# A change to a kernel

A Trainium2 kernel in raw Bass for eight cores. Each change is traced through the code before it is run; then its result is given, and at the end why.

## The inputs

From the reference program:

~~~python
kernel_name = 'mk_conv_preact_d2_conv_nchw256_b1e158'
_drawn_inputs = setup_inputs
def setup_inputs(seed: int = 0):
    np.random.seed(seed)
    _w = jnp.asarray
    def _rec_inputs():
        import jax
        import jax.numpy as jnp
        _gk = jax.random.key(seed)
        x = -0.000125 + 0.9999 * jax.random.normal(jax.random.fold_in(_gk, 1), (8, 256, 128, 128), jnp.float32)
        return x
    x = _rec_inputs()
    def _L0_conv_setup():
        import jax, jax.numpy as jnp
        import numpy as np
        HEADS = 4
        DIM_HEAD = 32
        EPS = 1e-05
        key = jax.random.key(seed)
        ks = jax.random.split(key, 4)
        B, dim, H, W = (8, 256, 128, 128)
        hidden = HEADS * DIM_HEAD
        x = jax.random.normal(ks[0], (B, dim, H, W), dtype=jnp.float32)
        qkv_w = jax.random.normal(ks[1], (3 * hidden, dim), dtype=jnp.float32) * (1.0 / np.sqrt(dim))
        conv_w = jax.random.normal(ks[2], (dim, hidden), dtype=jnp.float32) * (1.0 / np.sqrt(hidden))
        conv_b = jax.random.normal(ks[3], (dim,), dtype=jnp.float32) * 0.01
        gamma = jnp.ones((dim,), dtype=jnp.float32)
        beta = jnp.zeros((dim,), dtype=jnp.float32)
        return {'x': x, 'qkv_w': qkv_w, 'conv_w': conv_w, 'conv_b': conv_b, 'gamma': gamma, 'beta': beta}
    _L0_conv_all = _L0_conv_setup()
    _L0_conv_in = {k: v for k, v in _L0_conv_all.items() if k in ('qkv_w', 'conv_w', 'conv_b', 'gamma', 'beta', )}
    del _L0_conv_all
    def _L1_conv_setup():
        import jax, jax.numpy as jnp
        import numpy as np
        key = jax.random.key(seed)
        k1, k2, k3, k4 = jax.random.split(key, 4)
        B, C, O, H, W = (32, 256, 256, 56, 56)
        HID = max(C // 16, 8)
        x = jax.random.normal(k1, (B, C, H, W), dtype=jnp.float32)
        w_conv = jax.random.normal(k2, (O, C, 1, 1), dtype=jnp.float32) / np.sqrt(C)
        w_se1 = jax.random.normal(k3, (HID, C), dtype=jnp.float32) / np.sqrt(C)
        w_se_out = jax.random.normal(k4, (O * C, HID), dtype=jnp.float32) / np.sqrt(HID)
        return {'x': x, 'w_conv': w_conv, 'w_se1': w_se1, 'w_se_out': w_se_out}
    _L1_conv_all = _L1_conv_setup()
    _L1_conv_in = {k: v for k, v in _L1_conv_all.items() if k in ('w_conv', 'w_se1', 'w_se_out', )}
    del _L1_conv_all
    return {
        "x": x,
        "L0_conv_qkv_w": _L0_conv_in["qkv_w"],
        "L0_conv_conv_w": _L0_conv_in["conv_w"],
        "L0_conv_conv_b": _L0_conv_in["conv_b"],
        "L0_conv_gamma": _L0_conv_in["gamma"],
        "L0_conv_beta": _L0_conv_in["beta"],
        "L1_conv_w_conv": _L1_conv_in["w_conv"],
        "L1_conv_w_se1": _L1_conv_in["w_se1"],
        "L1_conv_w_se_out": _L1_conv_in["w_se_out"],
    }
def setup_inputs(seed=0):
    import zlib
    import numpy as np
    out = dict(_drawn_inputs(seed))
    spreads = {'L0_conv_gamma': (1.0, 0.6), 'L0_conv_beta': (0.0, 0.1)}
    factors = {'L0_conv_qkv_w': 8.0, 'L0_conv_conv_w': 8.0, 'L0_conv_conv_b': 8.0}
    for name, (base, spread) in spreads.items():
        noise = np.random.default_rng([zlib.crc32(name.encode()), seed]).standard_normal(out[name].shape)
        drawn = base * np.exp(spread * noise) if base else spread * noise
        out[name] = jnp.asarray(drawn.astype(out[name].dtype))
    for name, factor in factors.items():
        out[name] = (out[name] * factor).astype(out[name].dtype)
    return out
~~~

## The kernel

This version passes the check below. Parts that the changes do not touch are left out, as marked.

~~~python
import concourse.bass as bass
from concourse import mybir
from contextlib import ExitStack
F32 = mybir.dt.float32
F32R = mybir.dt.float32r
ALU = mybir.AluOpType
ACT = mybir.ActivationFunctionType
AXX = mybir.AxisListType.X
P = 128
HEADS, DH = 4, 32
HID = HEADS * DH
GC = 8
T = 512
NT = T // P
EPS = 1e-5
BIG = 3.0e38
PARTS = ((0, 0), (0, 1), (1, 0))
TERMS_PE = 8
def block_program(nc, x, x_tok, qkv_t, conv_t, vecs_in, w1_t, se1_t, se_w, out):
    NCH = x.shape[0]
    NH = x.shape[2]
    N = NCH * T
    C = NH * P
    J = se1_t.shape[2]
    S1C = C + 2
    TERMS_DVE = J - TERMS_PE
    PAIRS = NCH // 2
    pieces = [(c, 2) for c in range(0, NCH - 8, 2)] + [(c, 1) for c in range(NCH - 8, NCH - 1)]
    q_dram = nc.dram_tensor("q_dram", (NCH, P, T), F32, kind="Internal").ap()
    se_dram = nc.dram_tensor("se_dram", (P, J, C), F32, kind="Internal").ap()
    ctx = ExitStack()
    with ctx:
        def sb(name, shape, dtype=F32):
            return ctx.enter_context(nc.sbuf_tensor(name, shape, dtype))
        def sem(name):
            return ctx.enter_context(nc.semaphore(name))
        x_sb = sb("x_sb", [P, NCH, NH, T])
# ... lines 38 to 43 left out
        WB = wT[:, :, 0:C]
        wqk = sb("wqk", [P, 2, NH, 2 * HID], F32R)
        MThl = wqk[:, :, :, :].rearrange("p s h o -> p (s h o)")[:, 0:2 * C].rearrange("p (s c) -> p s c", s=2)
# ... lines 47 to 50 left out
        work = sb("work", [P, 8 * T])
# ... lines 52 to 56 left out
        e_hl = sb("e_hl", [P, NT, 2, P], F32R)
        WS = e_hl[:, :, :, :].rearrange("p t s c -> p (t s c)").rearrange("p (s h o) -> p s h o", s=2, h=NH)
        xhl = sb("xhl", [P, 2, 2, NH, T], F32R)
        qhl = sb("qhl", [P, 2, 2 * T], F32R)
        qhl_tok = qhl[:, :, :].rearrange("p u (t s c) -> p u t s c", t=NT, s=2)
        x1_first = qhl[:, :, :].rearrange("p u n -> p (u n)").rearrange("p (s h n) -> p s h n", s=2, h=NH)
        xt = sb("xt", [P, 2, NT * C])
        xt_v = xt[:, :, :].rearrange("p u (t c) -> p u t c", t=NT)
        xt_hl = sb("xt_hl", [P, NT, S1C + C], F32R)
        ql = [xt[:, :, :].rearrange("p u c -> p (u c)")[:, n * T:(n + 1) * T] for n in range(4)]
        qm = sb("qm", [P, NT * HEADS])
        qsum = sb("qsum", [P, NT * HEADS])
        negk = sb("negk", [P, 1])
        negmax = sb("negmax", [P, 2])
        alpha = sb("alpha", [P, 2])
        acc = sb("acc", [P, S1C])
# ... lines 73 to 77 left out
        MT = sb("MT", [P, C])
# ... lines 79 to 89 left out
        qs = bn_rest[:, 0:NCH]
        qinv = bn_rest[:, NCH:NCH + 2 * NT * HEADS].rearrange("p (u a) -> p u a", u=2)
        hid = convT[:, 0:4 * J].rearrange("p (s j) -> p s j", s=4)
        se1R = convT[:, 4 * J:(4 + NH) * J].rearrange("p (h j) -> p h j", h=NH)
        sq = convT[:, (4 + NH) * J:(4 + NH) * J + NH * PAIRS].rearrange("p (h c) -> p h c", h=NH)
        xt_flat = xt_hl[:, :, :].rearrange("p t c -> p (t c)")
        q_parts = [WS[:, :, :, :].rearrange("p s h o -> p s (h o)")]
        q_parts += [qhl[:, u, :].rearrange("p (s n) -> p s n", s=2) for u in range(2)]
        q_parts += [xt_flat[:, 0:2 * T].rearrange("p (s n) -> p s n", s=2)]
        NQB = len(q_parts)
        scratch = xt_flat[:, 2 * T:4 * T].rearrange("p (c n) -> p c n", c=2)
        se_sb = [xhl[:, :, :, :, :].rearrange("p u s h n -> p (u s h n)").bitcast(F32).rearrange("p (j o) -> p j o", j=J),
                 work[:, :].rearrange("p (j o) -> p j o", j=J)]
        diag = [xt[:, :, :].rearrange("p u c -> p (u c)")[:, n * P:(n + 1) * P] for n in range(TERMS_PE)]
        PS = ctx.enter_context(nc.psum_tensor("PS", [P, 8, T], F32))
        ps_k = [PS[:, 0, :], PS[:, 7, :]]
        ps_qc, ps_qt, ps_eT, ps_qT = PS[:, 1, :], PS[:, 2, :], PS[:, 3, :], PS[:, 4, :]
        ps_S, ps_gram = PS[:, 5, 0:S1C], PS[:, 6, 0:2 * HID]
        ring = [PS[:, 0, :], PS[:, 7, :], PS[:, 1, :], PS[:, 2, :]]
        ps_sT, ps_ctx = [PS[:, 3, 0:P], PS[:, 2, 0:P]], PS[:, 3, C:C + P]
        ps_mt, ps_gm = PS[:, 5, 0:C], PS[:, 3, 0:C]
        ps_wb = [PS[:, 5, 0:C], PS[:, 6, 0:C]]
        ps_gmean, ps_gvar, ps_const = (PS[:, 4, n:n + NH] for n in (0, 8, 16))
        ps_hid = PS[:, 4, 32:32 + J]
        ps_ymean, ps_yvar = PS[:, 4, 64:64 + NH], PS[:, 4, 72:72 + NH]
# ... lines 115 to 118 left out
        se_bounced, se_in = sem("se_bounced"), [sem(f"se_in{h}") for h in range(NH)]
# ... lines 120 to 127 left out
        eT_ps, eh_ready, el_ready, S_ps, acc_done = (sem(n) for n in ("eT_ps", "eh_ready", "el_ready", "S_ps", "acc_done"))
        xth_ready, xtl_ready = sem("xth_ready"), sem("xtl_ready")
        qc_ps, qc_sb, qt_ps, q_shift = (sem(n) for n in ("qc_ps", "qc_sb", "qt_ps", "q_shift"))
        q_exp, q_inv, qn_ready, qh_ready, ql_ready = (sem(n) for n in ("q_exp", "q_inv", "qn_ready", "qh_ready", "ql_ready"))
        qT_ps, qT_sb, gram_ps = sem("qT_ps"), sem("qT_sb"), sem("gram_ps")
        q_st = [sem(f"q_st{u}") for u in range(2)]
        sT_ps, sT_act, sT_dve, ctx_ps, ctxm_ready, mt_ps = (
            sem(n) for n in ("sT_ps", "sT_act", "sT_dve", "ctx_ps", "ctxm_ready", "mt_ps"))
        mth_ready, mtl_ready, mt_ready = (sem(n) for n in ("mth_ready", "mtl_ready", "mt_ready"))
        gram_ready, mu_ready, gm_ps, ymean_ps, pz_ready, yvar_ps, yvar_ready, ydev_ready = (
            sem(n) for n in ("gram_ready", "mu_ready", "gm_ps", "ymean_ps", "pz_ready", "yvar_ps", "yvar_ready", "ydev_ready"))
        q_in = [sem(f"q_in{n}") for n in range(4)]
        mixh_dve, mixh_act, mixl_ready = sem("mixh_dve"), sem("mixh_act"), sem("mixl_ready")
        ring_full, ring_used, sq_done = sem("ring_full"), sem("ring_used"), sem("sq_done")
        mean1_ready, gmean1_ps, var1_ready, gvar1_ps, gvar1_ready, dev1_ready = (
            sem(n) for n in ("mean1_ready", "gmean1_ps", "var1_ready", "gvar1_ps", "gvar1_ready", "dev1_ready"))
        se1r_ready, hidden_ps, hidden_exp, hid_ready = (sem(n) for n in ("se1r_ready", "hidden_ps", "hidden_exp", "hid_ready"))
        diag_ready, wb_step, wb_ps, wb_ready, wsh_ready, ws_ready, const_ps = (
            sem(n) for n in ("diag_ready", "wb_step", "wb_ps", "wb_ready", "wsh_ready", "ws_ready", "const_ps"))
        x1h_ready, x1l_pool, x1l_dve, x1_used = (sem(n) for n in ("x1h_ready", "x1l_pool", "x1l_dve", "x1_used"))
        stored = sem("stored")
        SE_PIECES = 4
        SE_IN = 16 * SE_PIECES
        MIXED = NH * NCH
        block = ctx.enter_context(nc.Block())
        def mix_high_ready(engine, n):
            engine.wait_ge(q_in[n % 4], 16 * (n // 4 + 1))
            if n >= NQB:
                engine.wait_ge(ring_full, NH * (n - NQB + 1))
            elif n in (1, 2):
                engine.wait_ge(gram_ps, NCH - 2 + n)
            else:
                engine.wait_ge(S_ps, NCH)
        @block.sync
        def _(sp):
            for n, (c, size) in enumerate(pieces):
                sp.dma_start(x_sb[:, c:c + size, :, :].rearrange("p c h n -> p c (h n)"),
                             x[c:c + size].rearrange("c p h n -> p c (h n)")).then_inc(x_in[n], 16)
                if n == 1:
                    sp.dma_start(wT[:, :, :], qkv_t).then_inc(wqk_in, 16)
            for h in range(NH):
                sp.dma_start(x_sb[:, NCH - 1, h, :], x[NCH - 1, :, h, :]).then_inc(x_last[h], 16)
            def load_tokens(g):
                u = g % 2
                if g >= 2:
                    sp.wait_ge(xtl_ready, g - 1)
                sp.dma_start(xt_v[:, u, :, :], x_tok[g]).then_inc(xt_in[u], 16)
            def spill(g):
                sp.wait_ge(qT_sb, g + 1)
                sp.dma_start(q_dram[g], qT[:, g % 2, :]).then_inc(q_st[g % 2], 16)
            def load_queries(n):
                if n >= 4:
                    sp.wait_ge(mixl_ready, n - 3)
                sp.dma_start(ql[n % 4], q_dram[n]).then_inc(q_in[n % 4], 16)
            for g in range(2):
                load_tokens(g)
            sp.dma_start(convT[:, :], conv_t).then_inc(wc_in, 16)
            sp.dma_start(vecs[:, :, :], vecs_in).then_inc(vec_in, 16)
            sp.dma_start(w1T[:, :, :], w1_t).then_inc(w1_in, 16)
            sp.dma_start(se1T[:, :, :], se1_t).then_inc(se1_in, 16)
            sp.dma_start(se_dram, se_w[0]).then_inc(se_bounced, 16)
            for g in range(NCH):
                if g >= 1:
                    spill(g - 1)
                if g + 2 < NCH:
                    load_tokens(g + 2)
            for u in range(2):
                sp.wait_ge(q_st[u], 16 * (NCH // 2 - 1))
            sp.wait_ge(xtl_ready, NCH - 1)
            for n in range(2):
                load_queries(n)
            sp.wait_ge(xtl_ready, NCH)
            for n in range(2, 4):
                load_queries(n)
            spill(NCH - 1)
            for u in range(2):
                sp.wait_ge(q_st[u], 16 * (NCH // 2))
            sp.wait_ge(gram_ps, NCH)
            sp.wait_ge(se_bounced, 16)
            for n in range(4, NCH):
                load_queries(n)
                k, rest = divmod(n - 6, 3)
                if rest == 0 and 0 <= k < NH * SE_PIECES:
                    h, k = divmod(k, SE_PIECES)
                    js = slice(k * (J // SE_PIECES), (k + 1) * (J // SE_PIECES))
                    sp.dma_start(se_sb[h][:, js, :], (se_dram, se_w[1])[h][:, js, :]).then_inc(se_in[h], 16)
            for n in range(NCH):
                if n < NCH - 1:
                    sp.wait_ge(ring_used, MIXED + NH * (n + 1))
                    sp.dma_start(out[n], x_sb[:, n, :, :]).then_inc(stored, 16)
                else:
                    for h in range(NH):
                        sp.wait_ge(ring_used, MIXED + NH * n + h + 1)
                        sp.dma_start(out[n, :, h, :], x_sb[:, n, h, :]).then_inc(stored, 16)
            sp.wait_ge(stored, 16 * (NCH - 1 + NH))
        @block.gpsimd
        def _(pool):
            gp = nc.gpsimd
            steps = [0]
            def step(ins):
                steps[0] += 1
                ins.then_inc(pool_step, 1)
                pool.wait_ge(pool_step, steps[0])
            step(gp.memset(ident[:, :], 0.0))
            step(gp.affine_select(out=ident[:, :], in_=ident[:, :], compare_op=ALU.not_equal, fill=1.0,
# ... lines 233 to 242 left out
            pool.sem_inc(consts, 1)
            pool.wait_ge(xgvar_ready, 1)
            gp.tensor_tensor(RR, S1, powers[:, :], ALU.pow).then_inc(xdev_ready, 1)
            def low_tokens(g):
                pool.wait_ge(xth_ready, g + 1)
                gp.tensor_tensor(xt_hl[:, :, S1C:S1C + C], xt_v[:, g % 2, :, :], xt_hl[:, :, 0:C].bitcast(F32),
                                 ALU.subtract).then_inc(xtl_ready, 1)
            low_tokens(0)
            for g in range(NCH):
                u = g % 2
                pool.wait_ge(q_inv, g + 1)
                q4 = q_sb[:, u, :, :].rearrange("p (t e) d -> p t e d", e=HEADS)
                gp.tensor_tensor(q4, q4, qinv[:, u, :].rearrange("p (t e) -> p t e", e=HEADS)[:, :, :, None]
                                 .to_broadcast([P, NT, HEADS, DH]), ALU.mult).then_inc(qn_ready, 1)
                if g + 1 < NCH:
                    low_tokens(g + 1)
                if g == NCH - 1:
                    break
                pool.wait_ge(qh_ready, g + 1)
                gp.tensor_tensor(qhl_tok[:, u, :, 1, :], q_tok[:, u, :, :], qhl_tok[:, u, :, 0, :].bitcast(F32),
                                 ALU.subtract).then_inc(ql_ready, 1)
            def mix_low(n):
                pool.wait_ge((mixh_dve, mixh_act)[n % 2], n // 2 + 1)
                gp.tensor_tensor(q_parts[n % NQB][:, 1, :], ql[n % 4], q_parts[n % NQB][:, 0, :].bitcast(F32),
                                 ALU.subtract).then_inc(mixl_ready, 1)
            for n in range(2):
                mix_low(n)
            pool.wait_ge(yvar_ready, 1)
            gp.tensor_tensor(RS, VB, powers[:, :], ALU.pow).then_inc(ydev_ready, 1)
            for n in range(2, NCH):
                mix_low(n)
            def low(n, h):
                pool.wait_ge(x1h_ready, NH * n + h + 1)
                dst = x1_first if n == 0 else xhl[:, n % 2, :, :, :]
                gp.tensor_tensor(dst[:, 1, h, :], x_sb[:, n, h, :], dst[:, 0, h, :].bitcast(F32),
                                 ALU.subtract).then_inc(x1l_pool, 1)
            pool.wait_ge(gvar1_ready, 1)
            gp.tensor_tensor(R1, S1, powers[:, :], ALU.pow).then_inc(dev1_ready, 1)
            for h in range(NH):
                low(0, h)
# ... lines 283 to 285 left out
        def _(act):
# ... lines 287 to 291 left out
            def high(g):
                if g >= 2:
                    act.wait_ge(qc_ps, g - 1)
                sc.activation(xhl[:, g % 2, 0, :, :], x_sb[:, g, :, :], ACT.Copy).then_inc(xh_ready, 1)
            act.wait_ge(x_in[0], 16)
            for g in range(2):
                high(g)
            act.wait_ge(xdev_ready, 1)
            for w in (1, 0):
                cols = slice(w * HID, (w + 1) * HID)
                for h in range(NH):
                    sc.activation(wqk[:, 0, h, cols], wT[:, h, cols], ACT.Copy, scale=RR[:, h:h + 1]).then_inc(wh_ready, 1)
            def exp_k(g):
                u = g % 2
                act.wait_ge(negmax_ready, g + 1)
                if g >= 2:
                    act.wait_ge(eT_ps, g - 1)
                sc.activation(e_k[:, u, :], ps_k[u], ACT.Exp, bias=negmax[:, u:u + 1]).then_inc(ek_ready, 1)
                if g >= 2:
                    act.wait_ge(acc_done, g - 1)
                sc.activation(alpha[:, u:u + 1], negmax[:, 1 - u:2 - u], ACT.Exp, scale=-1.0,
                              bias=negmax[:, u:u + 1]).then_inc(alpha_ready, 1)
            def copy_eT(g):
                act.wait_ge(eT_ps, g + 1)
                if g >= 1:
                    act.wait_ge(S_ps, g)
                sc.activation(e_hl[:, :, 0, :], ps_eT.rearrange("p (t c) -> p t c", t=NT), ACT.Copy).then_inc(eh_ready, 1)
            def high_tokens(g):
                act.wait_ge(xt_in[g % 2], 16 * (g // 2 + 1))
                if g >= 1:
                    act.wait_ge(S_ps, g)
                sc.activation(xt_hl[:, :, 0:C], xt_v[:, g % 2, :, :], ACT.Copy).then_inc(xth_ready, 1)
            def copy_qc(g):
                act.wait_ge(qc_ps, g + 1)
                if g >= 2:
                    act.wait_ge(qt_ps, g - 1)
                sc.activation(qc[:, g % 2, :], ps_qc, ACT.Identity, bias=qbias[:, 0:1]).then_inc(qc_sb, 1)
            def exp_q(g):
                act.wait_ge(q_shift, g + 1)
                sc.activation(q_sb[:, g % 2, :, :], q_sb[:, g % 2, :, :], ACT.Exp).then_inc(q_exp, 1)
            def high_q(g):
                act.wait_ge(qn_ready, g + 1)
                if g >= 2:
                    act.wait_ge(gram_ps, g - 1)
                sc.activation(qhl_tok[:, g % 2, :, 0, :], q_tok[:, g % 2, :, :], ACT.Copy).then_inc(qh_ready, 1)
            def copy_qT(g):
                act.wait_ge(qT_ps, g + 1)
                if g >= 2:
                    act.wait_ge(q_st[g % 2], 16 * (g // 2))
                sc.activation(qT[:, g % 2, :], ps_qT, ACT.Copy, accum_out=qs[:, g:g + 1]).then_inc(qT_sb, 1)
            high_tokens(0)
            act.wait_ge(qbias_ps, 1)
            sc.activation(qbias[:, :], ps_qbias, ACT.Copy).then_inc(qbias_ready, 1)
            for g in range(NCH + 1):
                if g >= 1:
# ... lines 347 to 358 left out
                if 1 <= g < NCH:
                    high_tokens(g)
                if g + 2 < NCH:
                    high(g + 2)
            act.wait_ge(vbias_ps, 1)
            sc.activation(vbias[:, :], ps_vbias, ACT.Copy).then_inc(vbias_ready, 1)
            high_q(NCH - 1)
            copy_qT(NCH - 1)
            act.wait_ge(sT_ps, 1)
            sc.activation(sT[:, 0, :], ps_sT[0], ACT.Copy, scale=RR[:, 0:1]).then_inc(sT_act, 1)
            act.wait_ge(mt_ps, 1)
            sc.activation(MT[:, :], ps_mt, ACT.Copy).then_inc(mt_ready, 1)
            sc.activation(MThl[:, 0, :], ps_mt, ACT.Copy).then_inc(mth_ready, 1)
            def squares(n):
                for h in range(NH):
                    act.wait_ge(ring_used, NH * (2 * n + 1) + h + 1)
                    if n + h >= 1:
                        act.wait_ge(sq_done, NH * n + h)
                    sc.activation(scratch, x_sb[:, 2 * n:2 * n + 2, h, :], ACT.Square, bias=NB[:, h:h + 1],
                                  accum_out=sq[:, h, n:n + 1]).then_inc(sq_done, 1)
            def mix_high(n):
                if n < NCH:
                    mix_high_ready(act, n)
                    sc.activation(q_parts[n % NQB][:, 0, :], ql[n % 4], ACT.Copy).then_inc(mixh_act, 1)
            for n in range(1, NQB, 2):
                mix_high(n)
            for n in range(PAIRS):
                mix_high(NQB + 2 * n + 1)
                squares(n)
            act.wait_ge(ring_full, MIXED)
            for h in range(NH):
                sc.activation(x1_first[:, 0, h, :], x_sb[:, 0, h, :], ACT.Copy).then_inc(x1h_ready, 1)
            act.wait_ge(hidden_ps, 1)
            sc.activation(hid[:, 0, :], ps_hid, ACT.Exp, scale=-1.0).then_inc(hidden_exp, 1)
            act.wait_ge(hid_ready, 1)
            for n in range(TERMS_PE):
                j = TERMS_DVE + n
                sc.activation(diag[n], ident[:, :], ACT.Copy, scale=hid[:, 3, j:j + 1]).then_inc(diag_ready, 1)
            for h in range(NH):
                act.wait_ge(wb_ready, h + 1)
                sc.activation(WS[:, 0, h, :], WB[:, h, :], ACT.Copy, scale=R1[:, h:h + 1]).then_inc(wsh_ready, 1)
            for n in range(1, NCH):
                for h in range(NH):
                    if n >= 3:
                        if h == 0:
                            act.wait_ge(x1_used, n - 2)
                        else:
                            act.wait_ge(ring_full, MIXED + NH * (n - 1))
                    sc.activation(xhl[:, n % 2, 0, h, :], x_sb[:, n, h, :], ACT.Copy).then_inc(x1h_ready, 1)
        @block.tensor
        def _(pe):
# ... lines 410 to 412 left out
            def warm(n):
                for _ in range(n):
                    mm(ps_k[0][:, 0:P], ident[:, :], ident[:, :], start=True, stop=True)
            pe.wait_ge(x_in[-3], 16)
            warm(16)
            pe.wait_ge(xstat_ready, 1)
            mm(ps_gmean, group[:, :], mv[:, :, 0], start=True, stop=True).then_inc(xmean_ps, 1)
            pe.wait_ge(xvar_ready, 1)
            mm(ps_gvar, group[:, :], SVAR, start=True, stop=True).then_inc(xgvar_ps, 1)
            def project(dst, g, w):
                n = 0
                for h in range(NH):
                    if g == 0:
                        pe.wait_ge(wl_ready, NH * (1 - w) + h + 1)
                    for a, b in PARTS:
                        last = mm(dst, wqk[:, a, h, w * HID:(w + 1) * HID], xhl[:, g % 2, b, h, :],
                                  start=(n == 0), stop=(n == len(PARTS) * NH - 1))
                        n += 1
                return last
            def product_k(g):
                pe.wait_ge(xl_ready, g + 1)
                if g >= 2:
                    pe.wait_ge(ek_ready, g - 1)
                project(ps_k[g % 2], g, 1).then_inc(k_ps, 1)
            def product_q(g):
                if g >= 1:
                    pe.wait_ge(qc_sb, g)
                project(ps_qc, g, 0).then_inc(qc_ps, 1)
            def tokens_of(dst, src):
                for t in range(NT):
                    last = transpose(dst[:, t * P:(t + 1) * P], src[:, t * P:(t + 1) * P], ident[:, :])
                return last
            def transpose_k(g):
                pe.wait_ge(ek_ready, g + 1)
                if g >= 1:
                    pe.wait_ge(el_ready, g)
                tokens_of(ps_eT, e_k[:, g % 2, :]).then_inc(eT_ps, 1)
            def transpose_q(g):
                pe.wait_ge(qc_sb, g + 1)
                if g >= 1:
                    pe.wait_ge(q_shift, g)
                tokens_of(ps_qt, qc[:, g % 2, :]).then_inc(qt_ps, 1)
            def transpose_back(g):
                pe.wait_ge(qn_ready, g + 1)
                if g >= 1:
                    pe.wait_ge(qT_sb, g)
                for t in range(NT):
                    last = transpose(ps_qT[:, t * P:(t + 1) * P], q_tok[:, g % 2, t, :], ident[:, :])
                last.then_inc(qT_ps, 1)
            def product_S(g):
                pe.wait_ge(el_ready, g + 1)
                pe.wait_ge(xtl_ready, g + 1)
                if g >= 1:
                    pe.wait_ge(acc_done, g)
                for t in range(NT):
                    high, low = xt_hl[:, t, 0:S1C], xt_hl[:, t, S1C:S1C + C]
                    mm(ps_S, e_hl[:, t, 0, :], high, start=(t == 0), stop=False)
                    mm(ps_S[:, 0:C], e_hl[:, t, 0, :], low, start=False, stop=False)
                    last = mm(ps_S, e_hl[:, t, 1, :], high, start=False, stop=(t == NT - 1))
                last.then_inc(S_ps, 1)
            def gram_matrix(g):
                pe.wait_ge(ql_ready, g + 1)
                for t in range(NT):
                    last = mm(ps_gram, qhl_tok[:, g % 2, t, 0, :],
                              qhl_tok[:, g % 2, t, :, :].rearrange("p s c -> p (s c)"),
                              start=(g == 0 and t == 0), stop=(g == NCH - 1 and t == NT - 1))
                last.then_inc(gram_ps, 1)
# ... lines 480 to 525 left out
            pe.wait_ge(ctxm_ready, 1)
            mm(ps_mt, ctxm[:, :], convT[:, :], start=True, stop=True).then_inc(mt_ps, 1)
            def mixed(n):
                pe.wait_ge(mixl_ready, n + 1)
                for h in range(NH):
                    if n >= 2:
                        pe.wait_ge(ring_used, NH * (n - 2) + h + 1)
                    for m, (a, b) in enumerate(PARTS):
                        last = mm(ring[n % 2 * NH + h], MThl[:, a, h * P:(h + 1) * P], q_parts[n % NQB][:, b, :],
                                  start=(m == 0), stop=(m == len(PARTS) - 1))
                    last.then_inc(ring_full, 1)
            pe.wait_ge(qc_sb, NCH)
            pe.wait_ge(q_shift, NCH)
            warm(2)
            pe.wait_ge(mt_ready, 1)
            pe.wait_ge(gram_ready, 1)
            mm(ps_gm, gram_q[:, :], MT[:, :], start=True, stop=True).then_inc(gm_ps, 1)
            pe.wait_ge(mu_ready, 1)
            for h in range(NH):
                ins = mm(ps_ymean[:, h:h + 1], MT[:, h * P:(h + 1) * P], mu[:, 1:2], start=True, stop=True)
            ins.then_inc(ymean_ps, 1)
            pe.wait_ge(pz_ready, 1)
            for h in range(NH):
                ins = mm(ps_yvar[:, h:h + 1], pz[:, h * P:(h + 1) * P], ones[:, 0:1], start=True, stop=True)
            ins.then_inc(yvar_ps, 1)
            pe.wait_ge(mtl_ready, 1)
            for n in range(NCH):
                mixed(n)
            pe.wait_ge(ring_used, MIXED - 2)
            warm(8)
            pe.wait_ge(mean1_ready, 1)
            mm(ps_gmean, group[:, :], MEAN1, start=True, stop=True).then_inc(gmean1_ps, 1)
            warm(3)
            pe.wait_ge(var1_ready, 1)
            mm(ps_gvar, group[:, :], SVAR, start=True, stop=True).then_inc(gvar1_ps, 1)
            pe.wait_ge(w1_in, 16)
            warm(6)
# ... lines 563 to 569 left out
            for h in range(NH):
                pe.wait_ge(se_in[h], SE_IN)
                for n in range(TERMS_PE):
                    if h == 0:
# ... lines 574 to 576 left out
            for n in range(NCH):
                parts = x1_first if n == 0 else xhl[:, n % 2, :, :, :]
                for o in range(NH):
                    pe.wait_ge(ring_used, MIXED + NH * (n - 2) + o + 1)
                order = [(h, o) for h in range(NH) for o in range(NH)]
                if n == NCH - 1:
# ... lines 583 to 605 left out
        def _(dve):
            v_ = nc.vector
            def low(g):
                dve.wait_ge(xh_ready, g + 1)
                v_.tensor_tensor(xhl[:, g % 2, 1, :, :], x_sb[:, g, :, :], xhl[:, g % 2, 0, :, :].bitcast(F32),
                                 ALU.subtract).then_inc(xl_ready, 1)
# ... lines 612 to 648 left out
            def maximum_k(g):
                u = g % 2
                dve.wait_ge(k_ps, g + 1)
                v_.tensor_reduce(negk[:, :], ps_k[u], axis=AXX, op=ALU.max, negate=True)
                dve.drain()
                if g >= 1:
                    dve.wait_ge(alpha_ready, g)
                v_.tensor_tensor(negmax[:, u:u + 1], negmax[:, 1 - u:2 - u], negk[:, :], ALU.min)\
                  .then_inc(negmax_ready, 1)
            def shift_q(g):
                u = g % 2
                dve.wait_ge(qt_ps, g + 1)
                q4 = ps_qt.rearrange("p (t e d) -> p t e d", t=NT, d=DH)
                qm4 = qm[:, :].rearrange("p (t e) -> p t e", e=HEADS)
                v_.tensor_reduce(qm4, q4, axis=AXX, op=ALU.max)
                dve.drain()
                if g >= 2:
                    dve.wait_ge(qT_ps, g - 1)
                    dve.wait_ge(ql_ready, g - 1)
                v_.tensor_tensor(q_sb[:, u, :, :].rearrange("p (t e) d -> p t e d", e=HEADS), q4,
                                 qm4[:, :, :, None].to_broadcast([P, NT, HEADS, DH]), ALU.subtract).then_inc(q_shift, 1)
            def sums_q(g):
                u = g % 2
                dve.wait_ge(q_exp, g + 1)
                v_.tensor_reduce(qsum[:, :], q_sb[:, u, :, :], axis=AXX, op=ALU.add)
                dve.drain()
                if g >= 2:
                    dve.wait_ge(qn_ready, g - 1)
                v_.reciprocal(qinv[:, u, :], qsum[:, :]).then_inc(q_inv, 1)
            def accumulate(g):
                u = g % 2
                dve.wait_ge(S_ps, g + 1)
                dve.wait_ge(alpha_ready, g + 1)
                v_.scalar_tensor_tensor(acc[:, :], acc[:, :], alpha[:, u:u + 1], ps_S, ALU.mult, ALU.add)\
                  .then_inc(acc_done, 1)
            def low_e(g):
                dve.wait_ge(eh_ready, g + 1)
                v_.tensor_tensor(e_hl[:, :, 1, :], ps_eT.rearrange("p (t c) -> p t c", t=NT),
                                 e_hl[:, :, 0, :].bitcast(F32), ALU.subtract).then_inc(el_ready, 1)
            for g in range(NCH + 1):
                if g >= 1:
# ... lines 690 to 704 left out
            dve.drain()
            u = (NCH - 1) % 2
            dve.wait_ge(qh_ready, NCH)
            v_.tensor_tensor(qhl_tok[:, u, :, 1, :], q_tok[:, u, :, :], qhl_tok[:, u, :, 0, :].bitcast(F32),
                             ALU.subtract).then_inc(ql_ready, 1)
            def mix_high(n):
                if n % 2 == 0 and n < NCH:
                    mix_high_ready(dve, n)
                    v_.tensor_copy(q_parts[n % NQB][:, 0, :], ql[n % 4]).then_inc(mixh_dve, 1)
            v_.reciprocal(sinv[:, :], acc[:, C:C + 1])
            dve.wait_ge(sT_ps, 1)
            v_.tensor_scalar(sT[:, 1, :], ps_sT[1], RR[:, 1:2], None, ALU.mult).then_inc(sT_dve, 1)
            mix_high(0)
            dve.wait_ge(vbias_ready, 1)
            dve.wait_ge(ctx_ps, 1)
            v_.scalar_tensor_tensor(ctxm[:, :], ps_ctx, sinv[:, 0:1], vbias[:, :], ALU.mult, ALU.add)
            dve.drain()
            v_.tensor_tensor(ctxm[:, :], ctxm[:, :], headmask[:, :], ALU.mult).then_inc(ctxm_ready, 1)
            dve.wait_ge(gram_ps, NCH)
            v_.tensor_copy(gram[:, :], ps_gram)
            dve.drain()
# ... lines 726 to 729 left out
            dve.drain()
            v_.tensor_scalar(mu[:, 1:2], mu[:, 0:1], 1.0 / N, None, ALU.mult).then_inc(mu_ready, 1)
            dve.wait_ge(mth_ready, 1)
            v_.tensor_tensor(MThl[:, 1, :], MT[:, :], MThl[:, 0, :].bitcast(F32), ALU.subtract).then_inc(mtl_ready, 1)
            dve.wait_ge(vec_in, 16)
            dve.wait_ge(gm_ps, 1)
# ... lines 736 to 743 left out
            dve.drain()
            dve.wait_ge(yvar_ps, 1)
            for h in range(NH):
                ins = v_.tensor_scalar(VB[:, h:h + 1], ps_yvar[:, h:h + 1], VAR1[:, h:h + 1], EPS, ALU.subtract, ALU.max)
            ins.then_inc(yvar_ready, 1)
            v_.tensor_tensor(TT, vecs[:, 0, :], TT, ALU.subtract)
            mix_high(2)
            dve.wait_ge(ydev_ready, 1)
            v_.tensor_tensor(A, RS, vecs[:, 1, :], ALU.mult)
            dve.drain()
            def add_mixed(n):
                for h in range(NH):
                    dve.wait_ge(ring_full, NH * n + h + 1)
                    v_.scalar_tensor_tensor(x_sb[:, n, h, :], ring[n % 2 * NH + h], A[:, h:h + 1], x_sb[:, n, h, :],
                                            ALU.mult, ALU.add).then_inc(ring_used, 1)
            for n in range(NCH):
                add_mixed(n)
                mix_high(n + NQB)
            v_.tensor_tensor(AD, A, DELTA, ALU.mult)
            v_.tensor_tensor(CC, TT, A, ALU.mult)
            dve.drain()
            v_.tensor_tensor(MEAN1, mv[:, :, 0], AD, ALU.add)
            v_.tensor_tensor(CC, CC, vecs[:, 2, :], ALU.add)
            dve.drain()
            v_.tensor_tensor(MEAN1, MEAN1, CC, ALU.add).then_inc(mean1_ready, 1)
            v_.tensor_tensor(D2, AD, AD, ALU.mult)
            dve.wait_ge(gmean1_ps, 1)
            v_.tensor_tensor(DEV1, MEAN1, ps_gmean, ALU.subtract)
            v_.tensor_tensor(VEC, CC, ps_gmean, ALU.subtract)
            dve.drain()
            v_.tensor_tensor(DEV, DEV1, DEV1, ALU.mult)
            dve.drain()
            v_.tensor_tensor(D2, DEV, D2, ALU.subtract)
            dve.wait_ge(sq_done, NH * PAIRS)
            v_.tensor_reduce(SQS, sq[:, :, :], axis=AXX, op=ALU.add)
            dve.drain()
            v_.scalar_tensor_tensor(SVAR, SQS, 1.0 / N, D2, ALU.mult, ALU.add).then_inc(var1_ready, 1)
            for h in range(NH):
                v_.tensor_scalar(spread[:, h, :], ones[:, :], DEV1[:, h:h + 1], None, ALU.mult)
            dve.wait_ge(gvar1_ps, 1)
            v_.tensor_scalar(S1, ps_gvar, EPS, None, ALU.add).then_inc(gvar1_ready, 1)
            dve.wait_ge(se1_in, 16)
            dve.wait_ge(dev1_ready, 1)
# ... lines 787 to 793 left out
            dve.drain()
            v_.tensor_tensor(hid[:, 3, :], ps_hid, hid[:, 2, :], ALU.mult).then_inc(hid_ready, 1)
            dve.drain()
            for h in range(NH):
                dve.wait_ge(se_in[h], SE_IN)
            for j in range(TERMS_DVE):
                for h in range(NH):
# ... lines 801 to 808 left out
            for h in range(NH):
                dve.wait_ge(wb_ps, h + 1)
                v_.tensor_tensor(WB[:, h, :], WB[:, h, :], ps_wb[h], ALU.add).then_inc(wb_ready, 1)
                dve.wait_ge(wsh_ready, h + 1)
                v_.scalar_tensor_tensor(WS[:, 1, h, :], WB[:, h, :], R1[:, h:h + 1],
                                        WS[:, 0, h, :].bitcast(F32), ALU.mult, ALU.subtract).then_inc(ws_ready, 1)
            for n in range(NCH):
                if n + 1 < NCH:
# ... lines 817 to 827 left out
def kernel(x, L0_conv_qkv_w, L0_conv_conv_w, L0_conv_conv_b, L0_conv_gamma, L0_conv_beta,
# ... lines 829 to 833 left out
    B, C, H, W = x.shape
    N, NH = H * W, C // P
    NCH = N // T
# ... lines 837 to 839 left out
    J = np.asarray(L1_conv_w_se1).shape[0]
# ... lines 841 to 855 left out
    ins = [nc.dram_tensor(name, a.shape, mybir.dt.from_np(a.dtype), kind="ExternalInput").ap()
           for name, a in maps[0].items()]
    out = nc.dram_tensor("x2", maps[0]["x"].shape, F32, kind="ExternalOutput").ap()
# ... lines 859 to 863 left out
~~~

## The check

Each version is built for the chip and then run in the instruction-level simulator with its race detector on. The run must end, and the outputs must be finite and agree with the reference within bounds. A version can fail by a data race, a semaphore race, a deadlock, NaN or inf, wrong values, a read of memory that it has not written, or a refusal by the build. The simulator fills memory that was never written with NaN and refuses most reads of bytes that still belong to an earlier tile.

## Change 1, to the kernel above

~~~diff
--- before.py
+++ after.py
@@ -63,7 +63,6 @@
         xt = sb("xt", [P, 2, NT * C])
         xt_v = xt[:, :, :].rearrange("p u (t c) -> p u t c", t=NT)
         xt_hl = sb("xt_hl", [P, NT, S1C + C], F32R)
-        ql = [xt[:, :, :].rearrange("p u c -> p (u c)")[:, n * T:(n + 1) * T] for n in range(4)]
         qm = sb("qm", [P, NT * HEADS])
         qsum = sb("qsum", [P, NT * HEADS])
         negk = sb("negk", [P, 1])
@@ -93,11 +92,17 @@
         se1R = convT[:, 4 * J:(4 + NH) * J].rearrange("p (h j) -> p h j", h=NH)
         sq = convT[:, (4 + NH) * J:(4 + NH) * J + NH * PAIRS].rearrange("p (h c) -> p h c", h=NH)
         xt_flat = xt_hl[:, :, :].rearrange("p t c -> p (t c)")
-        q_parts = [WS[:, :, :, :].rearrange("p s h o -> p s (h o)")]
-        q_parts += [qhl[:, u, :].rearrange("p (s n) -> p s n", s=2) for u in range(2)]
-        q_parts += [xt_flat[:, 0:2 * T].rearrange("p (s n) -> p s n", s=2)]
-        NQB = len(q_parts)
-        scratch = xt_flat[:, 2 * T:4 * T].rearrange("p (c n) -> p c n", c=2)
+        pair_slots = [xhl[:, 0, :, :, :],
+                      xt_flat[:, 0:4 * T].rearrange("p (c s n) -> p c s n", c=2, s=2),
+                      qhl[:, :, :].rearrange("p c (s n) -> p c s n", s=2)]
+        q_pairs = [pair_slots[n % 3] if n < 12 else pair_slots[1 + n % 2] for n in range(PAIRS)]
+        q_before = [n - 3 if n < 12 else (10, 11, 12, 13)[n - 12] for n in range(PAIRS)]
+        raw_slots = [xt[:, u, :].rearrange("p (c n) -> p c n", c=2) for u in range(2)]
+        raw_slots += [work[:, 2 * w * T:2 * (w + 1) * T].rearrange("p (c n) -> p c n", c=2) for w in (3, 0, 1, 2)]
+        raw_slot = [n % 6 if n < 12 else n % 2 for n in range(PAIRS)]
+        raw_use = [raw_slot[:n + 1].count(raw_slot[n]) for n in range(PAIRS)]
+        q_raw = [raw_slots[raw_slot[n]] for n in range(PAIRS)]
+        scratch = WS[:, 0, :, :].rearrange("p h o -> p (h o)")[:, None, :].to_broadcast([P, 4, T])
         se_sb = [xhl[:, :, :, :, :].rearrange("p u s h n -> p (u s h n)").bitcast(F32).rearrange("p (j o) -> p j o", j=J),
                  work[:, :].rearrange("p (j o) -> p j o", j=J)]
         diag = [xt[:, :, :].rearrange("p u c -> p (u c)")[:, n * P:(n + 1) * P] for n in range(TERMS_PE)]
@@ -105,6 +110,7 @@
         ps_k = [PS[:, 0, :], PS[:, 7, :]]
         ps_qc, ps_qt, ps_eT, ps_qT = PS[:, 1, :], PS[:, 2, :], PS[:, 3, :], PS[:, 4, :]
         ps_S, ps_gram = PS[:, 5, 0:S1C], PS[:, 6, 0:2 * HID]
+        mix_ring = [PS[:, 2 * n:2 * n + 2, :] for n in range(4)]
         ring = [PS[:, 0, :], PS[:, 7, :], PS[:, 1, :], PS[:, 2, :]]
         ps_sT, ps_ctx = [PS[:, 3, 0:P], PS[:, 2, 0:P]], PS[:, 3, C:C + P]
         ps_mt, ps_gm = PS[:, 5, 0:C], PS[:, 3, 0:C]
@@ -136,8 +142,8 @@
         mth_ready, mtl_ready, mt_ready = (sem(n) for n in ("mth_ready", "mtl_ready", "mt_ready"))
         gram_ready, mu_ready, gm_ps, ymean_ps, pz_ready, yvar_ps, yvar_ready, ydev_ready = (
             sem(n) for n in ("gram_ready", "mu_ready", "gm_ps", "ymean_ps", "pz_ready", "yvar_ps", "yvar_ready", "ydev_ready"))
-        q_in = [sem(f"q_in{n}") for n in range(4)]
-        mixh_dve, mixh_act, mixl_ready = sem("mixh_dve"), sem("mixh_act"), sem("mixl_ready")
+        q_in = [sem(f"q_in{n}") for n in range(6)]
+        mixh_dve, mixh_act, mixh_pool, mixl_ready = (sem(n) for n in ("mixh_dve", "mixh_act", "mixh_pool", "mixl_ready"))
         ring_full, ring_used, sq_done = sem("ring_full"), sem("ring_used"), sem("sq_done")
         mean1_ready, gmean1_ps, var1_ready, gvar1_ps, gvar1_ready, dev1_ready = (
             sem(n) for n in ("mean1_ready", "gmean1_ps", "var1_ready", "gvar1_ps", "gvar1_ready", "dev1_ready"))
@@ -148,16 +154,19 @@
         stored = sem("stored")
         SE_PIECES = 4
         SE_IN = 16 * SE_PIECES
-        MIXED = NH * NCH
+        MIXED = NH * PAIRS
+        SQUARES = PAIRS // 2 + 1
         block = ctx.enter_context(nc.Block())
         def mix_high_ready(engine, n):
-            engine.wait_ge(q_in[n % 4], 16 * (n // 4 + 1))
-            if n >= NQB:
-                engine.wait_ge(ring_full, NH * (n - NQB + 1))
-            elif n in (1, 2):
-                engine.wait_ge(gram_ps, NCH - 2 + n)
+            engine.wait_ge(q_in[raw_slot[n]], 16 * raw_use[n])
+            if n >= 3:
+                engine.wait_ge(ring_full, NH * (q_before[n] + 1))
+            elif n == 0:
+                engine.wait_ge(qc_ps, NCH - 1)
+            elif n == 1:
+                engine.wait_ge(S_ps, NCH)
             else:
-                engine.wait_ge(S_ps, NCH)
+                engine.wait_ge(gram_ps, NCH)
         @block.sync
         def _(sp):
             for n, (c, size) in enumerate(pieces):
@@ -176,9 +185,15 @@
                 sp.wait_ge(qT_sb, g + 1)
                 sp.dma_start(q_dram[g], qT[:, g % 2, :]).then_inc(q_st[g % 2], 16)
             def load_queries(n):
-                if n >= 4:
-                    sp.wait_ge(mixl_ready, n - 3)
-                sp.dma_start(ql[n % 4], q_dram[n]).then_inc(q_in[n % 4], 16)
+                if n >= 12:
+                    sp.wait_ge(mixl_ready, (7, 8, 13, 14)[n - 12])
+                elif n >= 6:
+                    sp.wait_ge(mixl_ready, n - 5)
+                sp.dma_start(q_raw[n], q_dram[2 * n:2 * n + 2].rearrange("c p n -> p c n"))\
+                  .then_inc(q_in[raw_slot[n]], 16)
+            def load_se(h, k):
+                js = slice(k * (J // SE_PIECES), (k + 1) * (J // SE_PIECES))
+                sp.dma_start(se_sb[h][:, js, :], (se_dram, se_w[1])[h][:, js, :]).then_inc(se_in[h], 16)
             for g in range(2):
                 load_tokens(g)
             sp.dma_start(convT[:, :], conv_t).then_inc(wc_in, 16)
@@ -194,23 +209,34 @@
             for u in range(2):
                 sp.wait_ge(q_st[u], 16 * (NCH // 2 - 1))
             sp.wait_ge(xtl_ready, NCH - 1)
-            for n in range(2):
-                load_queries(n)
+            load_queries(0)
+            sp.wait_ge(qt_ps, NCH)
+            load_queries(2)
+            sp.wait_ge(eT_ps, NCH)
+            load_queries(3)
             sp.wait_ge(xtl_ready, NCH)
-            for n in range(2, 4):
-                load_queries(n)
+            load_queries(1)
             spill(NCH - 1)
+            sp.wait_ge(ql_ready, NCH)
+            load_queries(4)
             for u in range(2):
                 sp.wait_ge(q_st[u], 16 * (NCH // 2))
-            sp.wait_ge(gram_ps, NCH)
+            load_queries(5)
             sp.wait_ge(se_bounced, 16)
-            for n in range(4, NCH):
+            sp.wait_ge(qc_ps, NCH)
+            for n in range(6, PAIRS):
                 load_queries(n)
-                k, rest = divmod(n - 6, 3)
-                if rest == 0 and 0 <= k < NH * SE_PIECES:
-                    h, k = divmod(k, SE_PIECES)
-                    js = slice(k * (J // SE_PIECES), (k + 1) * (J // SE_PIECES))
-                    sp.dma_start(se_sb[h][:, js, :], (se_dram, se_w[1])[h][:, js, :]).then_inc(se_in[h], 16)
+                if n in (8, 9):
+                    load_se(0, n - 6)
+                if n == 13:
+                    sp.wait_ge(mixl_ready, 9)
+                    load_se(1, 3)
+                    for k in range(3):
+                        sp.wait_ge(mixl_ready, 10 + k)
+                        load_se(1, k)
+                    sp.wait_ge(ring_full, NH * 10)
+                    for k in range(2):
+                        load_se(0, k)
             for n in range(NCH):
                 if n < NCH - 1:
                     sp.wait_ge(ring_used, MIXED + NH * (n + 1))
@@ -261,15 +287,25 @@
                 pool.wait_ge(qh_ready, g + 1)
                 gp.tensor_tensor(qhl_tok[:, u, :, 1, :], q_tok[:, u, :, :], qhl_tok[:, u, :, 0, :].bitcast(F32),
                                  ALU.subtract).then_inc(ql_ready, 1)
+            def mix_high(n):
+                mix_high_ready(pool, n)
+                gp.tensor_copy(q_pairs[n][:, :, 0, :], q_raw[n]).then_inc(mixh_pool, 1)
             def mix_low(n):
-                pool.wait_ge((mixh_dve, mixh_act)[n % 2], n // 2 + 1)
-                gp.tensor_tensor(q_parts[n % NQB][:, 1, :], ql[n % 4], q_parts[n % NQB][:, 0, :].bitcast(F32),
+                if n == 1:
+                    pool.wait_ge(mixh_dve, 1)
+                elif n % 2 == 0:
+                    pool.wait_ge(mixh_act, n // 2 + 1)
+                else:
+                    pool.wait_ge(mixh_pool, n // 2)
+                gp.tensor_tensor(q_pairs[n][:, :, 1, :], q_raw[n], q_pairs[n][:, :, 0, :].bitcast(F32),
                                  ALU.subtract).then_inc(mixl_ready, 1)
-            for n in range(2):
+            for n in range(3):
                 mix_low(n)
             pool.wait_ge(yvar_ready, 1)
             gp.tensor_tensor(RS, VB, powers[:, :], ALU.pow).then_inc(ydev_ready, 1)
-            for n in range(2, NCH):
+            for n in range(3, PAIRS):
+                if n % 2 == 1:
+                    mix_high(n)
                 mix_low(n)
             def low(n, h):
                 pool.wait_ge(x1h_ready, NH * n + h + 1)
@@ -362,29 +398,31 @@
                     high(g + 2)
             act.wait_ge(vbias_ps, 1)
             sc.activation(vbias[:, :], ps_vbias, ACT.Copy).then_inc(vbias_ready, 1)
+            def mix_high(n):
+                mix_high_ready(act, n)
+                sc.activation(q_pairs[n][:, :, 0, :], q_raw[n], ACT.Copy).then_inc(mixh_act, 1)
+            mix_high(0)
             high_q(NCH - 1)
             copy_qT(NCH - 1)
             act.wait_ge(sT_ps, 1)
             sc.activation(sT[:, 0, :], ps_sT[0], ACT.Copy, scale=RR[:, 0:1]).then_inc(sT_act, 1)
+            mix_high(2)
             act.wait_ge(mt_ps, 1)
             sc.activation(MT[:, :], ps_mt, ACT.Copy).then_inc(mt_ready, 1)
             sc.activation(MThl[:, 0, :], ps_mt, ACT.Copy).then_inc(mth_ready, 1)
-            def squares(n):
-                for h in range(NH):
-                    act.wait_ge(ring_used, NH * (2 * n + 1) + h + 1)
-                    if n + h >= 1:
-                        act.wait_ge(sq_done, NH * n + h)
-                    sc.activation(scratch, x_sb[:, 2 * n:2 * n + 2, h, :], ACT.Square, bias=NB[:, h:h + 1],
-                                  accum_out=sq[:, h, n:n + 1]).then_inc(sq_done, 1)
-            def mix_high(n):
-                if n < NCH:
-                    mix_high_ready(act, n)
-                    sc.activation(q_parts[n % NQB][:, 0, :], ql[n % 4], ACT.Copy).then_inc(mixh_act, 1)
-            for n in range(1, NQB, 2):
-                mix_high(n)
-            for n in range(PAIRS):
-                mix_high(NQB + 2 * n + 1)
-                squares(n)
+            def squares(n, h):
+                pairs = (2 * n, 2) if n < SQUARES - 2 else (SQUARES - 2 + n, 1)
+                act.wait_ge(ring_used, NH * (sum(pairs) - 1) + h + 1)
+                if n + h >= 1:
+                    act.wait_ge(sq_done, NH * n + h)
+                sc.activation(scratch[:, 0:2 * pairs[1], :], x_sb[:, 2 * pairs[0]:2 * sum(pairs), h, :], ACT.Square,
+                              bias=NB[:, h:h + 1], accum_out=sq[:, h, n:n + 1]).then_inc(sq_done, 1)
+            mix_high(4)
+            for n in range(SQUARES):
+                squares(n, 0)
+                if 2 * n + 6 < PAIRS:
+                    mix_high(2 * n + 6)
+                squares(n, 1)
             act.wait_ge(ring_full, MIXED)
             for h in range(NH):
                 sc.activation(x1_first[:, 0, h, :], x_sb[:, 0, h, :], ACT.Copy).then_inc(x1h_ready, 1)
@@ -530,9 +568,10 @@
                 for h in range(NH):
                     if n >= 2:
                         pe.wait_ge(ring_used, NH * (n - 2) + h + 1)
-                    for m, (a, b) in enumerate(PARTS):
-                        last = mm(ring[n % 2 * NH + h], MThl[:, a, h * P:(h + 1) * P], q_parts[n % NQB][:, b, :],
-                                  start=(m == 0), stop=(m == len(PARTS) - 1))
+                    for c in range(2):
+                        for m, (a, b) in enumerate(PARTS):
+                            last = mm(mix_ring[n % 2 * NH + h][:, c, :], MThl[:, a, h * P:(h + 1) * P],
+                                      q_pairs[n][:, c, b, :], start=(m == 0), stop=(m == len(PARTS) - 1))
                     last.then_inc(ring_full, 1)
             pe.wait_ge(qc_sb, NCH)
             pe.wait_ge(q_shift, NCH)
@@ -549,7 +588,9 @@
                 ins = mm(ps_yvar[:, h:h + 1], pz[:, h * P:(h + 1) * P], ones[:, 0:1], start=True, stop=True)
             ins.then_inc(yvar_ps, 1)
             pe.wait_ge(mtl_ready, 1)
-            for n in range(NCH):
+            for n in range(PAIRS):
+                if n == 1:
+                    pe.wait_ge(yvar_ready, 1)
                 mixed(n)
             pe.wait_ge(ring_used, MIXED - 2)
             warm(8)
@@ -708,13 +749,12 @@
             v_.tensor_tensor(qhl_tok[:, u, :, 1, :], q_tok[:, u, :, :], qhl_tok[:, u, :, 0, :].bitcast(F32),
                              ALU.subtract).then_inc(ql_ready, 1)
             def mix_high(n):
-                if n % 2 == 0 and n < NCH:
-                    mix_high_ready(dve, n)
-                    v_.tensor_copy(q_parts[n % NQB][:, 0, :], ql[n % 4]).then_inc(mixh_dve, 1)
+                mix_high_ready(dve, n)
+                v_.tensor_copy(q_pairs[n][:, :, 0, :], q_raw[n]).then_inc(mixh_dve, 1)
             v_.reciprocal(sinv[:, :], acc[:, C:C + 1])
             dve.wait_ge(sT_ps, 1)
             v_.tensor_scalar(sT[:, 1, :], ps_sT[1], RR[:, 1:2], None, ALU.mult).then_inc(sT_dve, 1)
-            mix_high(0)
+            mix_high(1)
             dve.wait_ge(vbias_ready, 1)
             dve.wait_ge(ctx_ps, 1)
             v_.scalar_tensor_tensor(ctxm[:, :], ps_ctx, sinv[:, 0:1], vbias[:, :], ALU.mult, ALU.add)
@@ -747,18 +787,16 @@
                 ins = v_.tensor_scalar(VB[:, h:h + 1], ps_yvar[:, h:h + 1], VAR1[:, h:h + 1], EPS, ALU.subtract, ALU.max)
             ins.then_inc(yvar_ready, 1)
             v_.tensor_tensor(TT, vecs[:, 0, :], TT, ALU.subtract)
-            mix_high(2)
             dve.wait_ge(ydev_ready, 1)
             v_.tensor_tensor(A, RS, vecs[:, 1, :], ALU.mult)
             dve.drain()
             def add_mixed(n):
                 for h in range(NH):
                     dve.wait_ge(ring_full, NH * n + h + 1)
-                    v_.scalar_tensor_tensor(x_sb[:, n, h, :], ring[n % 2 * NH + h], A[:, h:h + 1], x_sb[:, n, h, :],
-                                            ALU.mult, ALU.add).then_inc(ring_used, 1)
-            for n in range(NCH):
+                    v_.scalar_tensor_tensor(x_sb[:, 2 * n:2 * n + 2, h, :], mix_ring[n % 2 * NH + h], A[:, h:h + 1],
+                                            x_sb[:, 2 * n:2 * n + 2, h, :], ALU.mult, ALU.add).then_inc(ring_used, 1)
+            for n in range(PAIRS):
                 add_mixed(n)
-                mix_high(n + NQB)
             v_.tensor_tensor(AD, A, DELTA, ALU.mult)
             v_.tensor_tensor(CC, TT, A, ALU.mult)
             dve.drain()
@@ -774,8 +812,8 @@
             v_.tensor_tensor(DEV, DEV1, DEV1, ALU.mult)
             dve.drain()
             v_.tensor_tensor(D2, DEV, D2, ALU.subtract)
-            dve.wait_ge(sq_done, NH * PAIRS)
-            v_.tensor_reduce(SQS, sq[:, :, :], axis=AXX, op=ALU.add)
+            dve.wait_ge(sq_done, NH * SQUARES)
+            v_.tensor_reduce(SQS, sq[:, :, 0:SQUARES], axis=AXX, op=ALU.add)
             dve.drain()
             v_.scalar_tensor_tensor(SVAR, SQS, 1.0 / N, D2, ALU.mult, ALU.add).then_inc(var1_ready, 1)
             for h in range(NH):
~~~

### Trace

1. The diff in order.
 - `ql` goes; `q_pairs` (slots in `xhl[:,0]`, `xt_flat`, `qhl`) and `q_raw` (six slots in `xt` and `work`) come; `scratch` moves to `WS[:,0]` with a broadcast.
 - `mix_ring`: four pairs of PSUM banks.
 - `q_in` grows to six semaphores, `mixh_pool` is new, `MIXED` becomes 32, `SQUARES` is 9; `mix_high_ready` is rewritten.
 - SP: pair loads, new waits, SE pieces reordered.
 - Pool: odd high halves from 3. ACT: even high halves, squares over four chunks. DVE: high half 1 only, two-chunk adds.
 - PE: two chunks per half, a `yvar_ready` wait before `mixed(1)`. The sum covers `sq[:, :, 0:SQUARES]`.

2. Sizes. N = 16384, NCH = 32, NH = 2, C = 256, PAIRS = 16, J = 16. `xt_flat` has 4*514 = 2056 elements, so `0:4*T` = 2048 fits. `qhl` and `xhl[:,0]` each hold 2048. `work` has 4096, four windows of 1024. `sq` ends at 96+32 = 128 in a 256-wide `convT`. No storage is added.

3. Pair slots. Slot 0 serves 0,3,6,9; slot 1 serves 1,4,7,10,12,14; slot 2 serves 2,5,8,11,13,15. `q_before` for 12..15 is 10,11,12,13, the previous user in each case. Pair 3 waits `ring_full` 2, pair 12 waits 22, pair 15 waits 28. First uses: pair 0 overwrites chunk 30's `xhl[:,0]` after `qc_ps` 31. `high(g)` already reuses that buffer on `qc_ps` alone. Pair 1 waits `S_ps` 32, the last read of `xt_hl`; pair 2 waits `gram_ps` 32, the last read of `qhl`. These hold.

4. Raw slots. Slot 0 serves 0,6,12,14 and slot 1 serves 1,7,13,15. `load_queries(6)` waits `mixl_ready` 1, load 11 waits 6, loads 12..15 wait 7,8,13,14: each is the previous user's low half. Does that cover the high half's reader as well? `mix_low` waits for `mixh_act`, `mixh_dve` or `mixh_pool` first, so yes. Counts: n=4 waits `mixh_act` 3 (0,2,4); n=3 waits `mixh_pool` 1; n=15 waits 7. That also puts a completion wait between the two Pool instructions. No two loads on one `q_in` are in flight together, because reuse follows consumption, so a count of 16*use means that load has landed.

5. First loads. Load 0 goes into `xt[:,0]` after `xtl_ready` 31 (chunk 30's tokens), load 1 into `xt[:,1]` after 32. Loads 2,3,4,5 go to `work` windows 3,0,1,2 after `qt_ps` 32, `eT_ps` 32, `ql_ready` 32 and `q_st` 256. These fit `qc`, `e_k`, `q_sb` and `qT` lying there; the views of `work` are in lines 52 to 56, left out, so that placement cannot be confirmed. `q_sb` also has the reader `transpose_back(31)`: `spill(31)` before load 4 waits `qT_sb` 32, which follows it. For `q_dram`, `q_st` 240 covers chunks up to 29. Could store 30 fill that count early? `copy_qT(30)` waits `q_st[0]` 240 before store 30 exists, so no. Loads 14 and 15 come after 256.

6. SE pieces. `se_sb[1]` piece k is `work` window k. Piece 3 is raw slot 2, last pair 8, `mixl_ready` 9; pieces 0,1,2 are slots 3,4,5, last pairs 9,10,11, waits 10,11,12. `se_sb[0]` pieces 2,3 are `xhl[:,1]`, guarded by `qc_ps` 32; pieces 0,1 are `xhl[:,0]`, last pair 9, `ring_full` 20. Four pieces each reach `SE_IN` = 64, and `se_bounced` is awaited earlier.

7. Is there a cycle at the start? ACT stops in `mix_high(0)` before `high_q(31)`. That needs load 0, which needs spill 30 and `xtl_ready` 31, neither of which depends on `high_q(31)`. DVE's `mix_high(1)` follows its last `ql_ready`. ACT's `mix_high(2)` needs `gram_ps` 32 and comes after `sT_act`; chunk 31's gram product is in left-out lines, but the printed PE code after the `ctxm_ready` wait has none, so it is issued before `mt_ps`. Pool's `mix_low(2)` stands before the `yvar_ready` wait and needs nothing from it. No cycle appears.

8. Steady state. ACT runs `squares(n,0)`, `mix_high(2n+6)`, `squares(n,1)`. `squares(0,0)` waits `ring_used` 3, pair 1. `mix_high(6)` waits `ring_full` 8, pair 3, whose high half is Pool's and waits for pair 0. For n=3, `mix_high(12)` waits 22, pair 10, whose high half was issued at n=2. For n=4, pair 14 waits 26, and load 14 needs `mixl_ready` 13 after SP's block at 13, which needs 12 and `ring_full` 20: all reachable. Pair 15 is symmetric on Pool. The chain ends.

9. PSUM. Even pairs use banks 0-3, odd ones 4-7. Before `mixed(0)`, PE has waited `qc_sb` 32 (bank 1), `q_shift` 32 (bank 2), `ctxm_ready` (the DVE read in bank 3 and, through the context product, the `sT` copies) and `pz_ready`. Bank 3 is new and holds `ps_gm`; its DVE read lies in left-out lines 736 to 743, and `pz_ready` is the signal that answers `gm_ps`. Before `mixed(1)`: bank 4 holds `ps_ymean` and `ps_yvar`, and the added `pe.wait_ge(yvar_ready, 1)` follows the last DVE read. Bank 5's ACT reads precede `mtl_ready`; bank 6's copy precedes `gram_ready`. For n≥2, `ring_used` 2(n-2)+h+1 is the same bank pair. The Trainium skill's PSUM page says engines collide per bank and quadrant, and here the DVE reader and PE writer are always in different banks or ordered.

10. After mixing. `ring_used` 30 frees banks 0-3, so `warm(8)` on bank 0 is safe. The final loop at n=0 writes banks 0 and 7, waiting only for 29 and 30, while pair 15 h1 used bank 7. Does that race? PE waited `mean1_ready` earlier, which DVE raises after every add. Closed. Store counts use `MIXED` and shift with it. `x1_first` over `qhl` waits `ring_full` 32, and `diag` over `xt[:,0]` follows the same wait.

11. Squares. n<7 covers pairs 2n and 2n+1; n=7 covers pair 14 and n=8 pair 15: all 32 chunks once. Eighteen `sq_done` increments match `NH * SQUARES`, and columns 0..8 are all written. `scratch` repeats one 512-element row four times as an output with step 0. Its values are never read; only `accum_out` matters. The skill's warning about repeated destinations is for DMA; for ACT it does not say. The earlier owner, `e_hl`, was last read before `S_ps` 32, far ahead of `ring_used` 3. ACT's later write of `WS[:,0]` comes through `wb_ready`, after DVE's `sq_done` wait.

12. Operands. The two-bank `mix_ring` read is the only PSUM input of the add, which is legal for VectorE; each matmul stays in one bank with its own start. Pool's `tensor_copy` is SBUF to SBUF. The low half subtracts the stored high half, so the split stays exact.

13. Weighing. No certain fault was met. The riskiest accesses are the early loads into `work`, closed by the waits on `qt_ps`, `eT_ps`, `ql_ready` and `q_st`, and bank 3 in `mixed(0)`, closed by `pz_ready`. What remains open is the repeated output row and the unprinted layout. The forecast is that the version passes.

Verdict before the run: it passes the check (chance of passing: 80 in 100).

### Result

The version was refused by the build.

~~~text
AssertionError: Activation output 0 (e_hl): the access pattern [[1024, 128], [0, 4], [1, 512]] ([step, count] pairs, steps in elements) names some elements more than once. No semaphore wait can go between two writes of one instruction, and bass does not define which of them stays (an accumulating DMA loses additions). Name each element once, or split the instruction into several, each waiting for the one before to complete.
  line 897, in kernel: block_program(nc, *ins, out)
  line 321, in block_program: @block.scalar
  line 422, in _: squares(n, 0)
  line 418, in squares: sc.activation(scratch[:, 0:2 * pairs[1], :], x_sb[:, 2 * pairs[0]:2 * sum(pairs), h, :], ACT.Square,
~~~

## Trying a fix

The build refuses output 0 of `squares(0, 0)`: pattern `[[1024, 128], [0, 4], [1, 512]]` on `e_hl`. Per partition it names 512 elements four times, because change 1 made `scratch` from `WS[:, 0]` with `to_broadcast([P, 4, T])`. Step 11 of the trace saw the step of 0 and let it pass because the values are never read; the rule holds for this instruction's output all the same. The two-chunk squares of pairs 14 and 15 repeat the row as well. A repair must supply one address per output element. Four chunks need 2048 elements and the whole of `e_hl` has 4*2*128 = 1024, while `xhl`, `xt_flat`, `qhl`, `xt` and `work` carry pairs or SE pieces. So each square takes one pair, 2*512 elements, and writes all of `e_hl` once. No other printed output is broadcast.

~~~diff
--- before.py
+++ after.py
@@ -103,5 +103,5 @@
         raw_use = [raw_slot[:n + 1].count(raw_slot[n]) for n in range(PAIRS)]
         q_raw = [raw_slots[raw_slot[n]] for n in range(PAIRS)]
-        scratch = WS[:, 0, :, :].rearrange("p h o -> p (h o)")[:, None, :].to_broadcast([P, 4, T])
+        scratch = WS[:, :, :, :].rearrange("p s h o -> p s (h o)")
         se_sb = [xhl[:, :, :, :, :].rearrange("p u s h n -> p (u s h n)").bitcast(F32).rearrange("p (j o) -> p j o", j=J),
                  work[:, :].rearrange("p (j o) -> p j o", j=J)]
@@ -156,5 +156,5 @@
         SE_IN = 16 * SE_PIECES
         MIXED = NH * PAIRS
-        SQUARES = PAIRS // 2 + 1
+        SQUARES = PAIRS
         block = ctx.enter_context(nc.Block())
         def mix_high_ready(engine, n):
@@ -412,15 +412,14 @@
             sc.activation(MThl[:, 0, :], ps_mt, ACT.Copy).then_inc(mth_ready, 1)
             def squares(n, h):
-                pairs = (2 * n, 2) if n < SQUARES - 2 else (SQUARES - 2 + n, 1)
-                act.wait_ge(ring_used, NH * (sum(pairs) - 1) + h + 1)
+                act.wait_ge(ring_used, NH * n + h + 1)
                 if n + h >= 1:
                     act.wait_ge(sq_done, NH * n + h)
-                sc.activation(scratch[:, 0:2 * pairs[1], :], x_sb[:, 2 * pairs[0]:2 * sum(pairs), h, :], ACT.Square,
+                sc.activation(scratch, x_sb[:, 2 * n:2 * n + 2, h, :], ACT.Square,
                               bias=NB[:, h:h + 1], accum_out=sq[:, h, n:n + 1]).then_inc(sq_done, 1)
             mix_high(4)
             for n in range(SQUARES):
                 squares(n, 0)
-                if 2 * n + 6 < PAIRS:
-                    mix_high(2 * n + 6)
+                if n % 2 == 1 and n + 5 < PAIRS:
+                    mix_high(n + 5)
                 squares(n, 1)
             act.wait_ge(ring_full, MIXED)
~~~

Every scratch element is now named once. Sixteen squares per half give `sq_done` 32 and fill columns 0 to 15, which end at 128 in `convT`. High halves 6, 8, 10, 12 and 14 still follow the first square of pairs 1, 3, 5, 7 and 9, so no new cycle arises. `WS[:, 1]` is rewritten only after the `sq_done` wait. `NB` is likely complete before the first add. The main risk is a second fault, hidden by the early refusal, in the unprinted layout of `work`. Chance of passing: 83 in 100.

The patched version passed the check.

The run confirms that the refusal is gone and that no second fault shows in the check; the patched version was not run on a chip. The patch cures the fault for the check: each square names its output elements once. It gives up the four-chunk squares, so 32 activations do what 18 did. The forecast's word on `NB` guessed at left-out lines. The printed code shows no other output to mend.

## Why change 1 failed

The rule that decides comes from the build: one instruction's output must name each element once, whether or not its value is read, since no wait can stand between two writes of one instruction. Before the change, `scratch` was `xt_flat[:, 2 * T:4 * T]`, 1024 distinct elements for two chunks, and the `sq_done` waits ordered one square's writes after another's.

On a chip. The build refuses this version, so no program exists and nothing reaches a chip.

The trace in hindsight. Step 11 saw the repeated row and let it pass, because it took the warning on repeated destinations to concern DMA alone. That unread values make the repeat acceptable was assumed. Step 12, on operands, never examined this output, and step 13 left it merely "open" while forecasting a pass. The printed code puts the view from `to_broadcast([P, 4, T])` straight into the first argument of `sc.activation`. The broadcasts of `qinv` and `qm4` are inputs.

Step 13's "No certain fault was met" is therefore wrong, and it ranked the early loads into `work` and bank 3 as the riskiest accesses. The patched version keeps both as they were and passed. Step 5 says itself that the layout of `work` cannot be confirmed from the printed lines; the refusal does not bear on it.

To carry over. When a change gives an instruction's output a broadcast or overlapping view, write out its [step, count] pairs: this builder refuses an output that names an element more than once, as step 0 with count 4 does here, even if only `accum_out` is used.
